# A change to a kernel

A Trainium2 kernel in Tile for eight cores. Each change is traced through the code before it is run; then its result is given, and at the end why.

## The inputs

From the reference program:

~~~python
kernel_name = 'mk_adj_resnorm_d4_adj_r2_e7fe7d'
~~~

The reference program's inputs, by name, type and shape, before any split over the cores:

~~~text
x: bfloat16 [2048, 256]
adj: bfloat16 [2048, 2048]
L0_gnn_W_sa: bfloat16 [256, 256]
L0_gnn_a_sa: bfloat16 [1, 512]
L0_gnn_W_gcnb: bfloat16 [256, 256]
L0_gnn_b_gcnb: bfloat16 [256]
L0_gnn_Wa: bfloat16 [1, 512]
L0_gnn_ba: bfloat16 [1]
L0_gnn_Wb: bfloat16 [1, 512]
L0_gnn_bb: bfloat16 [1]
L1_gnn_W: bfloat16 [8, 256, 32]
L1_gnn_b: bfloat16 [8, 32]
L2_gnn_W: bfloat16 [256, 256]
L2_gnn_b: bfloat16 [256]
L3_gnn_W: bfloat16 [256, 256]
L3_gnn_b: bfloat16 [256]
~~~

## The kernel

This version passes the check below.

~~~python
from concourse import bass, mybir
from concourse.masks import make_identity
BF = mybir.dt.bfloat16
F32 = mybir.dt.float32
ALU = mybir.AluOpType
ACT = mybir.ActivationFunctionType
ENG = mybir.EngineType
C8 = ("core_a", "core_b", "hbm")
EPS = 1e-5
CC = 0.01 / 0.99
def input_shard_spec():
    return {"x": (C8, None), "adj": (C8, None)}
def kernel(tc, ins, outs):
    nc = tc.nc
    ins = {k: v[:] for k, v in ins.items()}
    out = outs[0]
    groups = [list(range(8))]
    with tc.sbuf_pool(name="sb", bufs=1) as sb, tc.psum_pool(name="ps", bufs=1) as ps:
        def S(shape, dt, name, **kw):
            return sb.tile(shape, dt, name=name, **kw)
        xg0 = [S([128, 8, 256], BF, f"xg0_{t}") for t in range(2)]
        srg = S([128, 8, 4], F32, "srg")
        xg = [[S([128, 8, 256], BF, f"xg_{l}_{t}") for t in range(2)] for l in range(4)]
        sg = [[S([128, 8, 1], F32, f"sg_{l}_{t}") for t in range(2)] for l in range(3)]
        shared = [a[:] for p in sg for a in p] + [a[:] for a in xg0] + [srg[:]] + [a[:] for p in xg for a in p]
        ones = S([128, 128], BF, "ones")
        nc.vector.memset(ones[:], 1.0)
        nc.scalar.preload_act_table_set("exp_and_others")
        epst = S([128, 1], F32, "epst")
        nc.vector.memset(epst[:], EPS)
        dge = S([128, 1], F32, "dge")
        nc.vector.memset(dge[:], 1e-8)
        mhalf = S([128, 1], F32, "mhalf")
        nc.vector.memset(mhalf[:], -0.5)
        x_own = S([128, 2, 256], BF, "x_own")
        nc.sync.dma_start(out=x_own[:], in_=ins["x"].rearrange("(t p) d -> p t d", p=128))
        wsa = S([128, 2, 256], BF, "wsa")
        nc.sync.dma_start(out=wsa[:], in_=ins["L0_gnn_W_sa"].rearrange("(h p) e -> p h e", p=128))
        a_row = S([1, 512], BF, "a_row")
        nc.scalar.dma_start(out=a_row[:], in_=ins["L0_gnn_a_sa"])
        wrow = S([8, 128], BF, "wrow")
        adjn = [S([128, 2, 512], BF, f"adjn{g}") for g in range(4)]
        adj_v = ins["adj"].rearrange("(t p) m -> p t m", p=128)
        def adj_ld(eng, g):
            eng.dma_start(out=adjn[g][:], in_=adj_v[:, :, g * 512 : (g + 1) * 512])
        adj_ld(nc.sync, 0)
        adj_ld(nc.sync, 1)
        adj_ld(nc.sync, 2)
        bab = S([128, 2], BF, "bab")
        babf = S([128, 2], F32, "babf")
        wg = S([128, 2, 258], BF, "wg")
        bg = S([128, 256], BF, "bg")
        w1 = S([128, 2, 256], BF, "w1")
        w2n = S([128, 2, 256], BF, "w2n")
        w3n = S([128, 2, 256], BF, "w3n")
        b1 = S([128, 256], BF, "b1")
        b2 = S([128, 256], BF, "b2")
        b3 = S([128, 256], BF, "b3")
        ident = S([128, 128], BF, "ident")
        make_identity(nc, ident[:])
        EN = {ENG.PE, ENG.DVE, ENG.Activation, ENG.Pool, ENG.SP}
        with tc.collective(replica_groups=groups, shared_outs=shared, sems=17) as cc, tc.manual_schedule(engines=EN):
            sems = list(cc.sems)
            def bcast(i, dst, src, pat):
                inc = cc.remote_dma_broadcast_einops(dst, src, remote_sem=sems[i], repeat=pat)
                cc.wait_inc(sems[i], inc, acquire=[dst])
            dmy = ps.tile([128, 512], F32, name="dmy", tag="dmy", bufs=1)
            def warm(n, dst=dmy):
                for _ in range(n):
                    nc.tensor.matmul(dst[:], lhsT=ones[:, 0:128], rhs=ones[:, 0:1].to_broadcast([128, 512]), start=True, stop=True, skip_group_check=True)
            def PT(shape, dt, name, tag, bufs):
                return ps.tile(shape, dt, name=name, tag=tag, bufs=bufs)
            aT = S([128, 16, 256], BF, "aT")
            tps = []
            def adj_t(g):
                tp = PT([128, 4, 256], BF, "tp", "tp", 2)
                tps.append(tp)
                for j in range(4):
                    for t in range(2):
                        nc.tensor.transpose(tp[:, j, t * 128 : (t + 1) * 128], adjn[g][:, t, j * 128 : (j + 1) * 128], ident[:])
            def adj_c(eng, g):
                (nc.scalar.copy if eng else nc.vector.tensor_copy)(aT[:, g * 4 : g * 4 + 4, :], tps[g][:])
            warm(5)
            a_ps = PT([128, 512], F32, "a_ps", "y", 2)
            nc.tensor.matmul(a_ps[:], lhsT=ones[0:1, 0:128], rhs=a_row[:], start=True, stop=True)
            xT_ps = PT([128, 2, 256], BF, "xT_ps", "acc1", 1)
            for t in range(2):
                for h in range(2):
                    nc.tensor.transpose(xT_ps[:, h, t * 128 : (t + 1) * 128], x_own[:, t, h * 128 : (h + 1) * 128], ident[:])
            xT = S([128, 2, 256], BF, "xT")
            nc.scalar.copy(xT[:], xT_ps[:])
            bcast(1, xg0[0][:], x_own[:, 0, :], "R p d -> S p R d")
            vf = S([128, 2, 2], F32, "vf")
            junk = S([128, 256], F32, "junk")
            vc = S([128, 2, 1], BF, "vc")
            vl = S([128, 2, 128], BF, "vl")
            def vec(s):
                for h in range(2):
                    nc.vector.scalar_tensor_tensor(
                        out=junk[:], in0=wsa[:, h, :], scalar=1.0, in1=a_ps[:, (1 - s) * 256 : (2 - s) * 256],
                        op0=ALU.mult, op1=ALU.mult, accum_out=vf[:, h, s : s + 1],
                    )
            vec(0)
            nc.vector.tensor_copy(vc[:], vf[:, :, 0:1])
            warm(1)
            adj_t(0)
            sr_ps = PT([128, 2], F32, "sr_ps", "y", 2)
            k = 0
            for t in range(2):
                for h in range(2):
                    nc.tensor.matmul(sr_ps[:, t : t + 1], lhsT=xT[:, h, t * 128 : (t + 1) * 128], rhs=vc[:, h, :], start=(k == 0), stop=(k == 3), skip_group_check=True)
                    k += 1
            sr = S([128, 2, 2], F32, "sr")
            nc.scalar.activation(sr[:, 1, :], sr_ps[:], ACT.Exp, scale=-0.01)
            nc.scalar.activation(sr[:, 0, :], sr_ps[:], ACT.Copy, scale=-1.0)
            adj_ld(nc.scalar, 3)
            bcast(0, srg[:], sr[:].rearrange("p a t -> p (a t)"), "R p f -> S p R f")
            bcast(2, xg0[1][:], x_own[:, 1, :], "R p d -> S p R d")
            nc.gpsimd.memset(wrow[0:1, 0:1], 0.0)
            nc.sync.dma_start(out=wrow[0:4, :], in_=ins["L0_gnn_Wa"].rearrange("o (k p) -> (o k) p", p=128))
            nc.sync.dma_start(out=wrow[4:8, :], in_=ins["L0_gnn_Wb"].rearrange("o (k p) -> (o k) p", p=128))
            nc.sync.dma_start(out=wg[:, :, 0:256], in_=ins["L0_gnn_W_gcnb"].rearrange("(h p) e -> p h e", p=128))
            nc.sync.dma_start(out=bg[:], in_=ins["L0_gnn_b_gcnb"].partition_broadcast(128))
            nc.sync.dma_start(out=bab[:, 0:1], in_=ins["L0_gnn_ba"].partition_broadcast(128))
            nc.sync.dma_start(out=bab[:, 1:2], in_=ins["L0_gnn_bb"].partition_broadcast(128))
            for h in range(2):
                nc.sync.dma_start(out=w1[:, h].rearrange("p (h e) -> p h e", h=8), in_=ins["L1_gnn_W"].rearrange("h (k p) e -> k p h e", p=128)[h])
            nc.sync.dma_start(out=b1[:], in_=ins["L1_gnn_b"].rearrange("h e -> (h e)").partition_broadcast(128))
            nc.sync.dma_start(out=w2n[:], in_=ins["L2_gnn_W"].rearrange("(h p) e -> p h e", p=128))
            nc.sync.dma_start(out=w3n[:], in_=ins["L3_gnn_W"].rearrange("(h p) e -> p h e", p=128))
            nc.sync.dma_start(out=b2[:], in_=ins["L2_gnn_b"].partition_broadcast(128))
            nc.sync.dma_start(out=b3[:], in_=ins["L3_gnn_b"].partition_broadcast(128))
            vec(1)
            adj_c(0, 0)
            for h in range(2):
                nc.vector.tensor_scalar(vl[:, h, :], ones[:, 0:128], vf[:, h, 1:2], None, op0=ALU.mult)
            adj_t(1)
            adj_c(1, 1)
            sl_ps = PT([128, 256], F32, "sl_ps", "sl", 1)
            for h in range(2):
                nc.tensor.matmul(sl_ps[:], lhsT=vl[:, h, :], rhs=xT[:, h, :], start=(h == 0), stop=(h == 1))
            accA = [PT([128, 264], F32, f"accA{t}", f"acc{t}", 1) for t in range(2)]
            lhs0 = lambda kk: xg0[kk // 8][:, kk % 8, :]
            def mm(acc, lhs, rhsT, t, ks, first, last):
                for i, (kk, c) in enumerate(ks):
                    for h in range(2):
                        nc.tensor.matmul(
                            acc[:, h * 128 : (h + 1) * 128], lhsT=lhs(kk)[:, h * 128 : (h + 1) * 128], rhs=rhsT[:, c, t * 128 : (t + 1) * 128],
                            start=(first and i == 0 and h == 0), stop=(last and i == len(ks) - 1 and h == 1), skip_group_check=True,
                        )
            KS = [[(t2 * 8 + r, r * 2 + t2) for r in range(8)] for t2 in range(2)]
            for t in range(2):
                mm(accA[t], lhs0, aT, t, KS[0][:2], True, False)
            for t in range(2):
                mm(accA[t], lhs0, aT, t, KS[0][2:4], False, False)
            adj_t(2)
            for t in range(2):
                mm(accA[t], lhs0, aT, t, KS[1][:4], False, False)
            dg_ps = PT([128, 4], F32, "dg_ps", "dmy", 1)
            def degrees(a, b):
                for kk in range(a, b):
                    for t in range(2):
                        nc.tensor.matmul(
                            dg_ps[:, t : t + 1], lhsT=aT[:, kk, t * 128 : (t + 1) * 128], rhs=ones[:, 0:1],
                            start=(t == 0 and kk == 0), stop=False, skip_group_check=True,
                        )
            degrees(0, 8)
            adj_t(3)
            wr_ps = PT([128, 8], BF, "wr_ps", "y", 2)
            nc.tensor.transpose(wr_ps[:], wrow[:], ident[0:8, 0:8])
            vx = S([128, 2, 3], BF, "vx")
            tab = S([128, 2, 2], F32, "tab")
            epn = S([128, 2], F32, "epn")
            eT = S([128, 16, 256], BF, "eT")
            qm = S([128, 16, 256], BF, "qm")
            ex = S([128, 16, 256], BF, "ex")
            def e_exp(g):
                for kk in range(g * 4, g * 4 + 4):
                    nc.scalar.activation(ex[:, kk, :], sl_ps[:], ACT.Exp, scale=-0.99, bias=srg[:, kk // 2, kk % 2 : kk % 2 + 1])
            def e_qm(g):
                for kk in range(g * 4, g * 4 + 4):
                    nc.vector.tensor_scalar(qm[:, kk, :], aT[:, kk, :], 0.0, srg[:, kk // 2, 2 + kk % 2 : 3 + kk % 2], op0=ALU.not_equal, op1=ALU.mult)
            def e_min(g):
                a, b = g * 4, g * 4 + 4
                nc.vector.tensor_tensor(eT[:, a:b, :], ex[:, a:b, :], qm[:, a:b, :], op=ALU.min)
            for g in range(4):
                e_exp(g)
            e_qm(0)
            adj_c(0, 2)
            e_qm(1)
            e_qm(2)
            adj_c(0, 3)
            wrs = S([128, 8], BF, "wrs")
            nc.vector.tensor_copy(wrs[:], wr_ps[:])
            wv = wrs[:].rearrange("p (w k) -> p k w", w=2)
            for h in range(2):
                nc.gpsimd.tensor_copy(vx[:, h, 0:2], wv[:, 2 + h])
                nc.gpsimd.tensor_copy(wg[:, h, 256:258], wv[:, h])
            nc.gpsimd.tensor_copy(vx[:, :, 2:3], vf[:, :, 1:2])
            nc.gpsimd.tensor_copy(babf[:], bab[:])
            e_min(1)
            e_min(0)
            for t in range(2):
                mm(accA[t], lhs0, aT, t, KS[0][4:6] + KS[1][4:6], False, False)
            for t in range(2):
                mm(accA[t], lhs0, aT, t, KS[0][6:] + KS[1][6:], False, True)
            def evac(eng, acc, name):
                s = S([128, 256], BF, name, tag="accs", bufs=4)
                if eng == 0:
                    nc.vector.tensor_copy(s[:], acc[:, 0:256])
                else:
                    nc.scalar.copy(s[:], acc[:, 0:256])
                return s
            KN = [(t2 * 8 + r, r * 2 + t2) for r in range(8) for t2 in range(2)]
            sm_ps = PT([128, 2, 3], F32, "sm_ps", "y", 2)
            k = 0
            for t in range(2):
                for h in range(2):
                    nc.tensor.matmul(sm_ps[:, t, :], lhsT=xT[:, h, t * 128 : (t + 1) * 128], rhs=vx[:, h, :], start=(k == 0), stop=(k == 3), skip_group_check=True)
                    k += 1
            sA = [evac(t, accA[t], f"sA{t}") for t in range(2)]
            e_qm(3)
            nc.vector.tensor_tensor(tab[:], sm_ps[:, :, 0:2], babf[:].unsqueeze(1).to_broadcast([128, 2, 2]), op=ALU.add)
            nc.scalar.activation(epn[:], sm_ps[:, :, 2], ACT.Exp, scale=0.01)
            e_min(2)
            e_min(3)
            dgm = S([128, 4], F32, "dgm")
            deg = dgm[:, 0:2]
            bst = S([128, 6], F32, "bst")
            bmv = S([128, 2], F32, "bmv")
            epd = S([128, 2], F32, "epd")
            nc.gpsimd.tensor_scalar(epn[:], epn[:], EPS, None, op0=ALU.mult)
            tb = S([128, 2, 256], F32, "tb")
            att = S([128, 2, 2], F32, "att")
            cst = S([128, 2, 2], F32, "cst")
            rc0 = S([128, 2], F32, "rc0")
            yb = [None, None]
            def post_a(t):
                yb[t] = PT([128, 258], F32, f"yb{t}", "y", 2)
                for h in range(2):
                    nc.tensor.matmul(yb[t][:], lhsT=sA[t][:, h * 128 : (h + 1) * 128], rhs=wg[:, h, :], start=(h == 0), stop=False, skip_group_check=True)
                nc.tensor.matmul(yb[t][:, 0:256], lhsT=ident[:], rhs=bg[:], start=False, stop=True, skip_group_check=True)
            def gate():
                for t in range(2):
                    nc.vector.tensor_tensor(cst[:, t, :], yb[t][:, 256:258], tab[:, t, :], op=ALU.add)
                w_mean(0, 0, 0)
                nc.scalar.activation(att[:], cst[:], ACT.Tanh, scale=0.5)
                nc.vector.tensor_scalar(cst[:], att[:], 0.5, 0.5, op0=ALU.mult, op1=ALU.add)
                nc.vector.reciprocal(rc0[:], cst[:, :, 0])
            def tbs(t):
                nc.scalar.activation(tb[:, t, :], yb[t][:, 0:256], ACT.Copy, scale=cst[:, t, 1:2])
            wn = [w2n, w3n]
            wnc = [S([128, 2, 256], BF, f"wnc{i}") for i in range(2)]
            wst = S([128, 4, 6], F32, "wst")
            wmv = S([128, 4, 2], F32, "wmv")
            def w_mean(step, i, h):
                j = 2 * i + h
                if step == 0:
                    nc.vector.bn_stats(wst[:, j, :], wn[i][:, h, :])
                elif step == 1:
                    nc.vector.bn_aggr(wmv[:, j, :], wst[:, j, :])
                else:
                    (nc.vector if i else nc.gpsimd).tensor_scalar(wnc[i][:, h, :], wn[i][:, h, :], wmv[:, j, 0:1], None, op0=ALU.subtract)
            accE = [PT([128, 264], F32, f"accE{t}", f"acc{t}", 1) for t in range(2)]
            mm(accE[0], lhs0, eT, 0, KN[:8], True, False)
            post_a(0)
            post_a(1)
            gate()
            tbs(0)
            w_mean(0, 0, 1)
            w_mean(0, 1, 0)
            mm(accE[0], lhs0, eT, 0, KN[8:], False, True)
            sE = [None, None]
            sE[0] = evac(1, accE[0], "sE0")
            tbs(1)
            dn_ps = PT([128, 2], F32, "dn_ps", "tp", 2)
            ca = S([128, 2], F32, "ca")
            def den(t):
                for kk, c in KN:
                    nc.tensor.matmul(dn_ps[:, t : t + 1], lhsT=eT[:, c, t * 128 : (t + 1) * 128], rhs=ones[:, 0:1], start=(t == 0 and c == 0), stop=(t == 1 and c == 15), skip_group_check=True)
                nc.vector.tensor_scalar(ca[:, t : t + 1], dn_ps[:, t : t + 1], epn[:, t : t + 1], rc0[:, t : t + 1], op0=ALU.add, op1=ALU.mult)
                if t == 0:
                    w_mean(1, 0, 0)
                    w_mean(1, 0, 1)
                nc.vector.reciprocal(ca[:, t : t + 1], ca[:, t : t + 1])
            den(0)
            w_mean(2, 0, 0)
            mm(accE[1], lhs0, eT, 1, KN[:2], True, False)
            ya = [None, None]
            z = [S([128, 256], F32, f"z{t}") for t in range(2)]
            th = [S([128, 256], F32, f"th{t}") for t in range(2)]
            u0 = [S([128, 256], BF, f"u0_{t}") for t in range(2)]
            def send(l, t, u):
                bcast(3 + 2 * l + t, xg[l][t][:], u[:], "R p d -> S p R d")
            def send_s(l, t, sc):
                bcast(11 + 2 * l + t, sg[l][t][:], sc[:], "R p f -> S p R f")
            onesd = S([128, 128], BF, "onesd")
            nc.gpsimd.memset(onesd[:], -1.0 / 256)
            w1c = S([128, 2, 256], BF, "w1c")
            wT = [S([128, 2, 256], BF, f"wT{i}") for i in range(2)]
            wp = PT([128, 2, 2, 256], BF, "wp", "sl", 1)
            def w_t(i):
                for oh in range(2):
                    for ih in range(2):
                        nc.tensor.transpose(wp[:, i, ih, oh * 128 : (oh + 1) * 128], wnc[i][:, oh, ih * 128 : (ih + 1) * 128], ident[:])
            dst_wc = []
            def center(src, dst, tag, bufs):
                wc = PT([128, 2, 256], F32, "wc", tag, bufs)
                dst_wc.append((dst, wc))
                for h in range(2):
                    nc.tensor.matmul(wc[:, h, :], lhsT=ident[:], rhs=src(h), start=(h == 0), stop=False, skip_group_check=True)
                    for h2 in range(2):
                        nc.tensor.matmul(wc[:, h, :], lhsT=onesd[:], rhs=src(h2), start=False, stop=(h == 1 and h2 == 1), skip_group_check=True)
            lnd = S([128, 2], F32, "lnd")
            lpd = S([128, 2], F32, "lpd")
            sqd = S([128, 2], F32, "sqd")
            def post_e(t):
                ya[t] = PT([128, 256], F32, f"ya{t}", "y", 2)
                for h in range(2):
                    nc.tensor.matmul(ya[t][:], lhsT=sE[t][:, h * 128 : (h + 1) * 128], rhs=wsa[:, h, :], start=(h == 0), stop=(h == 1))
                nc.vector.scalar_tensor_tensor(out=z[t][:], in0=ya[t][:], scalar=ca[:, t : t + 1], in1=tb[:, t, :], op0=ALU.mult, op1=ALU.add)
                nc.scalar.activation(th[t][:], z[t][:], ACT.Tanh, scale=0.5)
            def ln0(t):
                nc.vector.scalar_tensor_tensor(out=u0[t][:], in0=th[t][:], scalar=0.5, in1=x_own[:, t, :], op0=ALU.mult, op1=ALU.add)
                send(0, t, u0[t])
            mv = [[S([128, 2], F32, f"mv{l}_{t}") for t in range(2)] for l in range(4)]
            rs = [[S([128, 1], F32, f"rs{l}_{t}") for t in range(2)] for l in range(4)]
            aS = [S([128, 8, 256], BF, f"aS{t}") for t in range(2)]
            def sc_pool(l, t, r, n):
                hs = slice(n * 128, (n + 1) * 128)
                nc.gpsimd.tensor_scalar(aS[t][:, r, hs], aT[:, 2 * r + t, hs], sg[l - 1][t][:, r, :], None, op0=ALU.mult)
            def sc1(l, t, r):
                if l != 2 and (t, r) == (1, 6):
                    for n in range(2 if l == 3 else 1):
                        sc_pool(l, t, r, n)
                elif r % 4 == 3:
                    nc.scalar.activation(aS[t][:, r, :], aT[:, 2 * r + t, :], ACT.Copy, scale=sg[l - 1][t][:, r, :])
                else:
                    nc.vector.tensor_scalar(aS[t][:, r, :], aT[:, 2 * r + t, :], sg[l - 1][t][:, r, :], None, op0=ALU.mult)
            def scale_a(l, t, ra, rb):
                for r in range(ra, rb):
                    sc1(l, t, r)
            def stats(l, t, src):
                st = S([128, 6], F32, f"st{l}_{t}")
                nc.vector.bn_stats(st[:], src)
                if l in (0, 2) and t == 1:
                    sc1(l + 1, 0, 1 - l // 2)
                nc.vector.bn_aggr(mv[l][t][:], st[:])
            def rstd0(t):
                vv = S([128, 1], F32, f"vv{t}")
                if t == 0:
                    nc.vector.tensor_scalar(vv[:], mv[0][t][:, 1:2], EPS, None, op0=ALU.add)
                    nc.gpsimd.tensor_tensor(rs[0][t][:], vv[:], mhalf[:], op=ALU.pow)
                else:
                    nc.scalar.activation(vv[:], mv[0][t][:, 1:2], ACT.Ln, bias=epst[:])
                    nc.scalar.activation(rs[0][t][:], vv[:], ACT.Exp, scale=-0.5)
                send_s(0, t, rs[0][t])
            post_e(0)
            w_mean(0, 1, 1)
            w_mean(1, 1, 0)
            w_mean(1, 1, 1)
            mm(accE[1], lhs0, eT, 1, KN[2:], False, True)
            ln0(0)
            sE[1] = evac(1, accE[1], "sE1")
            stats(0, 0, u0[0][:])
            den(1)
            rstd0(0)
            w_mean(2, 0, 1)
            post_e(1)
            w_mean(2, 1, 0)
            w_mean(2, 1, 1)
            ln0(1)
            sc1(1, 0, 0)
            nc.scalar.preload_act_table_set("natural_log_exp_and_others")
            stats(0, 1, u0[1][:])
            rstd0(1)
            center(lambda h: w1[:, h, :], w1c, "tp", 2)
            degrees(8, 16)
            for ih in range(2):
                for oh in range(2):
                    nc.tensor.matmul(
                        dg_ps[:, 2 + ih : 3 + ih], lhsT=wnc[1][:, oh, ih * 128 : (ih + 1) * 128], rhs=onesd[:, 0:1],
                        start=False, stop=(ih == 1 and oh == 1), skip_group_check=True,
                    )
            w_t(1)
            bb = [[b1, b1], [S([128, 256], F32, f"bb2_{t}") for t in range(2)], [S([128, 256], F32, f"bb3_{t}") for t in range(2)]]
            def neg_mean(eng, t):
                eng.tensor_scalar(nmr[t][:], mv[2][t][:, 0:1], rsl[t][:], -1.0, op0=ALU.mult, op1=ALU.mult)
            nmr = [S([128, 1], F32, f"nmr{t}") for t in range(2)]
            def resid(l, t, u, sc, split=False):
                tmp = S([128, 256], F32, f"tmp{l}_{t}")
                if l == 3:
                    nc.scalar.activation(tmp[:], u, ACT.Identity, scale=sc[:], bias=nmr[t][:])
                else:
                    nc.vector.tensor_scalar(tmp[:], u, mv[l - 1][t][:, 0:1], sc[:], op0=ALU.subtract, op1=ALU.mult)
                return tmp if split else resid_b(l, t, tmp)
            def resid_b(l, t, tmp):
                rr = S([128, 256], BF, f"r{l}_{t}")
                nc.gpsimd.tensor_tensor(rr[:], tmp[:], bb[l - 1][t][:], op=ALU.add)
                return rr
            uu, rsl = u0, rs[0]
            for l in range(1, 4):
                cur = xg[l - 1]
                yprev = y if l > 1 else None
                acc = [PT([128, 264], F32, f"acc{l}_{t}", f"acc{t}", 1) for t in range(2)]
                y = [PT([128, 256], F32, f"yy{l}_{t}", "y", 2) for t in range(2)] if l < 3 else [a[:, 0:256] for a in acc]
                def mml(n, t, rs_, first, last):
                    for i, r in enumerate(rs_):
                        if l == 3:
                            nc.tensor.matmul(
                                y[n], lhsT=aS[t][:, r, n * 128 : (n + 1) * 128], rhs=cur[t][:, r, :],
                                start=(first and i == 0), stop=(last and i == len(rs_) - 1), skip_group_check=True,
                            )
                            continue
                        for h in range(2):
                            nc.tensor.matmul(
                                acc[n][:, h * 128 : (h + 1) * 128], lhsT=cur[t][:, r, h * 128 : (h + 1) * 128], rhs=aS[t][:, r, n * 128 : (n + 1) * 128],
                                start=(first and i == 0 and h == 0), stop=(last and i == len(rs_) - 1 and h == 1), skip_group_check=True,
                            )
                RO = [0, 1, 2, 4, 5, 6, 3, 7]
                rr = [None, None]
                scale_a(l, 0, (2, 0, 1)[l - 1], 8)
                src = [v[:] for v in uu] if l < 3 else [v[:] for v in yprev]
                if l < 3:
                    rr[0] = resid(l, 0, src[0], rsl[0], split=(l == 1))
                else:
                    rr[0] = rr3
                    neg_mean(nc.vector, 1)
                if l == 1:
                    w_t(0)
                    nc.vector.tensor_copy(wT[0][:], wp[:, 0])
                scale_a(l, 1, 0, 8)
                if l == 1:
                    rr[0] = resid_b(l, 0, rr[0])
                    sc_pool(l, 1, 6, 1)
                    nc.scalar.copy(w1c[:], dst_wc[0][1][:])
                if l != 2:
                    rr[1] = resid(l, 1, src[1], rsl[1])
                if l == 1:
                    nc.vector.tensor_copy(dgm[:], dg_ps[:])
                    nc.vector.tensor_scalar(epd[:], deg[:], 1e-8, EPS, op0=ALU.add, op1=ALU.mult)
                    for h in range(2):
                        nc.vector.tensor_scalar(wT[1][:, h, :], wp[:, 1, h], dgm[:, 2 + h : 3 + h], None, op0=ALU.add)
                    nc.gpsimd.tensor_scalar(bb[1][0][:], b2[:], deg[:, 0:1], None, op0=ALU.mult)
                def ident_r(t):
                    nc.tensor.matmul(y[t][:], lhsT=ident[:], rhs=rr[t][:], start=(l < 3), stop=False, skip_group_check=True)
                if l < 3:
                    for i, r in enumerate(RO):
                        for n in range(2):
                            mml(n, 0, [r], i == 0, False)
                else:
                    for i, r in enumerate(RO):
                        for n in range(2 if i < 5 else 1):
                            mml(n, 0, [r], i == 0, False)
                        if r == 3:
                            ident_r(0)
                def wmm(t, s):
                    if t == 0:
                        ident_r(t)
                    for h in range(2):
                        rhs = w1c[:, h, :] if l == 1 else wT[l - 2][:, h, :]
                        nc.tensor.matmul(y[t][:], lhsT=s[:, h * 128 : (h + 1) * 128], rhs=rhs, start=False, stop=(h == 1), skip_group_check=True)
                def rT_in(t):
                    for h in range(2):
                        nc.tensor.transpose(rT_ps[t][:, h], rr[t][:, h * 128 : (h + 1) * 128], ident[:])
                    (nc.scalar.copy if t else nc.vector.tensor_copy)(rT[t][:], rT_ps[t])
                def v_r(t):
                    for h in range(2):
                        nc.tensor.matmul(vp[t][:], lhsT=rT[t][:, h, :], rhs=wT[1][:, h, :], start=(h == 0), stop=False, skip_group_check=True)
                def v_s(t, s):
                    for h in range(2):
                        nc.tensor.matmul(vp[t][:], lhsT=s[:, h * 128 : (h + 1) * 128], rhs=w23[:, h, :], start=False, stop=(h == 1), skip_group_check=True)
                if l == 2:
                    rT_all = PT([128, 2, 2, 128], BF, "rT_all", "sl", 1)
                    rT_ps = [rT_all[:, t] for t in range(2)]
                    rT = [S([128, 2, 128], BF, f"rT{t}") for t in range(2)]
                    vp = [PT([128, 256], F32, f"vp{t}", "tp", 2) for t in range(2)]
                    rT_in(0)
                    rr[1] = resid(l, 1, src[1], rsl[1])
                    nc.vector.bn_stats(bst[:], b3[:])
                    nc.vector.bn_aggr(bmv[:], bst[:])
                    for t in range(2):
                        nc.gpsimd.tensor_scalar(bb[2][t][:], b3[:], bmv[:, 0:1], sqd[:, t : t + 1], op0=ALU.subtract, op1=ALU.mult)
                lv = [S([128, 1], F32, f"lv{l}_{t}") for t in range(2)]
                un = [S([128, 256], BF, f"u{l}_{t}") for t in range(2)]
                rq = [S([128, 1], F32, f"rq{t}") for t in range(2)] if l == 2 else rs[l]
                def ev(t):
                    nc.scalar.copy(un[t][:], y[t][:] if l == 1 else vp[t][:])
                    send(l, t, un[t])
                def rstd(t):
                    nc.scalar.activation(lv[t][:], mv[l][t][:, 1:2], ACT.Ln, bias=epst[:] if l < 3 else epd[:, t : t + 1])
                    nc.scalar.activation(rs[l][t][:], lv[t][:], ACT.Exp, scale=-0.5, bias=lnd[:, t : t + 1] if l == 2 else 0.0)
                    if l < 3:
                        send_s(l, t, rs[l][t])
                def rstd_q(t):
                    nc.scalar.activation(rq[t][:], lv[t][:], ACT.Exp, scale=-0.5, bias=lpd[:, t : t + 1])
                def fin(t):
                    nc.vector.tensor_scalar(un[t][:], y[t][:], rs[l][t][:], None, op0=ALU.mult)
                    send(l, t, un[t])
                if l == 3:
                    R1 = [0, 1, 3, 2, 6, 4, 7, 5]
                    mml(0, 1, R1, False, True)
                    mml(1, 0, RO[5:], False, False)
                    mml(1, 1, R1[:6], False, False)
                    ident_r(1)
                    mml(1, 1, R1[6:], False, True)
                else:
                    R1 = [0, 1, 3, 2, 4, 7, 5, 6] if l == 1 else RO
                    mml(0, 1, R1, False, True)
                if l < 3:
                    s0 = evac(1, acc[0], f"s{l}_0")
                if l == 2:
                    v_r(0)
                if l < 3:
                    mml(1, 1, R1[: 3 if l == 2 else 4], False, False)
                    if l == 2:
                        v_s(0, s0)
                    wmm(0, s0)
                    if l == 2:
                        ev(0)
                        rT_in(1)
                        mml(1, 1, R1[3:4], False, False)
                    mml(1, 1, R1[4:7], False, False)
                    mml(1, 1, R1[7:], False, True)
                    if l == 2:
                        v_r(1)
                    ident_r(1)
                if l < 3:
                    if l == 1:
                        ev(0)
                    if l == 1:
                        nc.scalar.activation(lnd[:], deg[:], ACT.Ln, bias=dge[:])
                        s1 = evac(1, acc[1], f"s{l}_1")
                        nc.gpsimd.tensor_scalar(bb[1][1][:], b2[:], deg[:, 1:2], None, op0=ALU.mult)
                    stats(l, 0, un[0][:] if l == 1 else y[0][:])
                    if l == 2:
                        rstd(0)
                        rstd_q(0)
                        rsl = rq
                        neg_mean(nc.gpsimd, 0)
                        s1 = evac(0, acc[1], f"s{l}_1")
                    if l == 2:
                        v_s(1, s1)
                    wmm(1, s1)
                    if l == 1:
                        rstd(0)
                    ev(1)
                    if l == 2:
                        rr3 = resid(3, 0, y[0][:], rq[0])
                    if l == 1:
                        w23 = S([128, 2, 256], BF, "w23")
                        gp = PT([128, 2, 256], F32, "gp", "tp", 2)
                        for ih in range(2):
                            for oh in range(2):
                                nc.tensor.matmul(
                                    gp[:, ih, :], lhsT=wnc[0][:, oh, ih * 128 : (ih + 1) * 128], rhs=wT[1][:, oh, :],
                                    start=(ih == 0 and oh == 0), stop=(ih == 1 and oh == 1), skip_group_check=True,
                                )
                        nc.scalar.copy(w23[:], gp[:])
                        nc.scalar.activation(sqd[:], lnd[:], ACT.Exp, scale=0.5)
                    stats(l, 1, un[1][:] if l == 1 else y[1][:])
                    rstd(1)
                    if l == 2:
                        rstd_q(1)
                    if l == 1:
                        nc.gpsimd.tensor_scalar(lpd[:], lnd[:], 0.5, None, op0=ALU.mult)
                        nc.gpsimd.tensor_scalar(lnd[:], lnd[:], -0.5, None, op0=ALU.mult)
                    warm(3 - l, PT([128, 512], F32, "dmy2", "dmy", 1))
                else:
                    for t in range(2):
                        nc.scalar.activation(junk[:], y[t][:], ACT.Square, scale=1.0 / 16, accum_out=mv[l][t][:, 1:2])
                        rstd(t)
                        fin(t)
                uu, rsl = un, rq
        ov = out.rearrange("(r t p) d -> t p r d", t=2, p=128)
        for t in range(2):
            nc.sync.dma_start(out=ov[t], in_=xg[3][t][:])
~~~

## The check

Each version is built for the chip and then run in the instruction-level simulator with its race detector on. The run must end, and the outputs must be finite and agree with the reference within bounds. A version can fail by a data race, a semaphore race, a deadlock, NaN or inf, wrong values, a read of memory that it has not written, or a refusal by the build. The simulator fills memory that was never written with NaN and refuses most reads of bytes that still belong to an earlier tile. Tile gives a tile its slot at its first write; tiles of one tag take their slots in the order in which the code first writes them, while other ready work may be reordered; a deadlock over slots is found when the kernel is built.

## Change 1, to the kernel above

~~~diff
--- before.py
+++ after.py
@@ -28,6 +28,10 @@
         nc.scalar.preload_act_table_set("exp_and_others")
         epst = S([128, 1], F32, "epst")
         nc.vector.memset(epst[:], EPS)
+        eps4 = S([128, 1], F32, "eps4")
+        nc.vector.memset(eps4[:], 4 * EPS)
+        four = S([128, 1], BF, "four")
+        nc.vector.memset(four[:], 4.0)
         dge = S([128, 1], F32, "dge")
         nc.vector.memset(dge[:], 1e-8)
         mhalf = S([128, 1], F32, "mhalf")
@@ -164,10 +168,13 @@
                             dg_ps[:, t : t + 1], lhsT=aT[:, kk, t * 128 : (t + 1) * 128], rhs=ones[:, 0:1],
                             start=(t == 0 and kk == 0), stop=False, skip_group_check=True,
                         )
-            degrees(0, 8)
+            mm(accA[0], lhs0, aT, 0, KS[0][4:6] + KS[1][4:6], False, False)
             adj_t(3)
             wr_ps = PT([128, 8], BF, "wr_ps", "y", 2)
             nc.tensor.transpose(wr_ps[:], wrow[:], ident[0:8, 0:8])
+            mm(accA[1], lhs0, aT, 1, KS[0][4:6] + KS[1][4:6], False, False)
+            accE = [PT([128, 264], F32, f"accE{t}", "tp", 2) for t in range(2)]
+            KN = [(t2 * 8 + r, r * 2 + t2) for r in range(8) for t2 in range(2)]
             vx = S([128, 2, 3], BF, "vx")
             tab = S([128, 2, 2], F32, "tab")
             epn = S([128, 2], F32, "epn")
@@ -186,9 +193,10 @@
             for g in range(4):
                 e_exp(g)
             e_qm(0)
+            e_qm(1)
             adj_c(0, 2)
-            e_qm(1)
             e_qm(2)
+            e_min(0)
             adj_c(0, 3)
             wrs = S([128, 8], BF, "wrs")
             nc.vector.tensor_copy(wrs[:], wr_ps[:])
@@ -198,10 +206,12 @@
                 nc.gpsimd.tensor_copy(wg[:, h, 256:258], wv[:, h])
             nc.gpsimd.tensor_copy(vx[:, :, 2:3], vf[:, :, 1:2])
             nc.gpsimd.tensor_copy(babf[:], bab[:])
+            x2 = S([128, 2, 256], BF, "x2")
+            for t in range(2):
+                nc.gpsimd.tensor_scalar(x2[:, t, :], x_own[:, t, :], 2.0, None, op0=ALU.mult)
+            e_qm(3)
             e_min(1)
-            e_min(0)
-            for t in range(2):
-                mm(accA[t], lhs0, aT, t, KS[0][4:6] + KS[1][4:6], False, False)
+            mm(accE[0], lhs0, eT, 0, KN[:4], True, False)
             for t in range(2):
                 mm(accA[t], lhs0, aT, t, KS[0][6:] + KS[1][6:], False, True)
             def evac(eng, acc, name):
@@ -211,7 +221,6 @@
                 else:
                     nc.scalar.copy(s[:], acc[:, 0:256])
                 return s
-            KN = [(t2 * 8 + r, r * 2 + t2) for r in range(8) for t2 in range(2)]
             sm_ps = PT([128, 2, 3], F32, "sm_ps", "y", 2)
             k = 0
             for t in range(2):
@@ -219,7 +228,6 @@
                     nc.tensor.matmul(sm_ps[:, t, :], lhsT=xT[:, h, t * 128 : (t + 1) * 128], rhs=vx[:, h, :], start=(k == 0), stop=(k == 3), skip_group_check=True)
                     k += 1
             sA = [evac(t, accA[t], f"sA{t}") for t in range(2)]
-            e_qm(3)
             nc.vector.tensor_tensor(tab[:], sm_ps[:, :, 0:2], babf[:].unsqueeze(1).to_broadcast([128, 2, 2]), op=ALU.add)
             nc.scalar.activation(epn[:], sm_ps[:, :, 2], ACT.Exp, scale=0.01)
             e_min(2)
@@ -229,8 +237,8 @@
             bst = S([128, 6], F32, "bst")
             bmv = S([128, 2], F32, "bmv")
             epd = S([128, 2], F32, "epd")
-            nc.gpsimd.tensor_scalar(epn[:], epn[:], EPS, None, op0=ALU.mult)
-            tb = S([128, 2, 256], F32, "tb")
+            nc.gpsimd.tensor_scalar(epn[:], epn[:], 4 * EPS, None, op0=ALU.mult)
+            tb = S([128, 2, 256], BF, "tb")
             att = S([128, 2, 2], F32, "att")
             cst = S([128, 2, 2], F32, "cst")
             rc0 = S([128, 2], F32, "rc0")
@@ -243,12 +251,26 @@
             def gate():
                 for t in range(2):
                     nc.vector.tensor_tensor(cst[:, t, :], yb[t][:, 256:258], tab[:, t, :], op=ALU.add)
-                w_mean(0, 0, 0)
+                w_mean(0, 0, 1)
                 nc.scalar.activation(att[:], cst[:], ACT.Tanh, scale=0.5)
-                nc.vector.tensor_scalar(cst[:], att[:], 0.5, 0.5, op0=ALU.mult, op1=ALU.add)
+                nc.vector.tensor_scalar(cst[:], att[:], 1.0, 1e-9, op0=ALU.add, op1=ALU.max)
                 nc.vector.reciprocal(rc0[:], cst[:, :, 0])
+            dn_ps = PT([128, 2], F32, "dn_ps", "sl", 1)
+            dinv = S([128, 2], F32, "dinv")
+            ca = S([128, 2], F32, "ca")
+            sc = S([128, 2], F32, "sc")
+            def den(t, a, b):
+                for kk, c in KN[a:b]:
+                    nc.tensor.matmul(dn_ps[:, t : t + 1], lhsT=eT[:, c, t * 128 : (t + 1) * 128], rhs=four[:], start=(t == 0 and c == 0), stop=(t == 1 and c == 15), skip_group_check=True)
+            def gate_den(t):
+                nc.vector.tensor_scalar(dinv[:, t : t + 1], dn_ps[:, t : t + 1], epn[:, t : t + 1], rc0[:, t : t + 1], op0=ALU.add, op1=ALU.mult)
+                nc.vector.tensor_scalar(sc[:, t : t + 1], dinv[:, t : t + 1], cst[:, t, 1:2], 0.25, op0=ALU.mult, op1=ALU.mult)
+                nc.vector.reciprocal(ca[:, t : t + 1], dinv[:, t : t + 1])
             def tbs(t):
-                nc.scalar.activation(tb[:, t, :], yb[t][:, 0:256], ACT.Copy, scale=cst[:, t, 1:2])
+                if t == 0:
+                    nc.vector.tensor_scalar(tb[:, t, :], yb[t][:, 0:256], sc[:, t : t + 1], None, op0=ALU.mult)
+                else:
+                    nc.scalar.activation(tb[:, t, :], yb[t][:, 0:256], ACT.Copy, scale=sc[:, t : t + 1])
             wn = [w2n, w3n]
             wnc = [S([128, 2, 256], BF, f"wnc{i}") for i in range(2)]
             wst = S([128, 4, 6], F32, "wst")
@@ -261,34 +283,30 @@
                     nc.vector.bn_aggr(wmv[:, j, :], wst[:, j, :])
                 else:
                     (nc.vector if i else nc.gpsimd).tensor_scalar(wnc[i][:, h, :], wn[i][:, h, :], wmv[:, j, 0:1], None, op0=ALU.subtract)
-            accE = [PT([128, 264], F32, f"accE{t}", f"acc{t}", 1) for t in range(2)]
-            mm(accE[0], lhs0, eT, 0, KN[:8], True, False)
+            mm(accE[0], lhs0, eT, 0, KN[4:8], False, False)
+            for t in range(2):
+                den(t, 0, 8)
             post_a(0)
             post_a(1)
+            w_mean(0, 0, 0)
             gate()
+            mm(accE[0], lhs0, eT, 0, KN[8:12], False, False)
+            den(0, 8, 16)
+            mm(accE[0], lhs0, eT, 0, KN[12:], False, True)
+            den(1, 8, 16)
+            sE = [None, None]
+            gate_den(0)
             tbs(0)
-            w_mean(0, 0, 1)
+            sE[0] = evac(1, accE[0], "sE0")
+            gate_den(1)
+            tbs(1)
             w_mean(0, 1, 0)
-            mm(accE[0], lhs0, eT, 0, KN[8:], False, True)
-            sE = [None, None]
-            sE[0] = evac(1, accE[0], "sE0")
-            tbs(1)
-            dn_ps = PT([128, 2], F32, "dn_ps", "tp", 2)
-            ca = S([128, 2], F32, "ca")
-            def den(t):
-                for kk, c in KN:
-                    nc.tensor.matmul(dn_ps[:, t : t + 1], lhsT=eT[:, c, t * 128 : (t + 1) * 128], rhs=ones[:, 0:1], start=(t == 0 and c == 0), stop=(t == 1 and c == 15), skip_group_check=True)
-                nc.vector.tensor_scalar(ca[:, t : t + 1], dn_ps[:, t : t + 1], epn[:, t : t + 1], rc0[:, t : t + 1], op0=ALU.add, op1=ALU.mult)
-                if t == 0:
-                    w_mean(1, 0, 0)
-                    w_mean(1, 0, 1)
-                nc.vector.reciprocal(ca[:, t : t + 1], ca[:, t : t + 1])
-            den(0)
+            w_mean(1, 0, 0)
+            w_mean(1, 0, 1)
             w_mean(2, 0, 0)
-            mm(accE[1], lhs0, eT, 1, KN[:2], True, False)
+            mm(accE[1], lhs0, eT, 1, KN[:5], True, False)
             ya = [None, None]
-            z = [S([128, 256], F32, f"z{t}") for t in range(2)]
-            th = [S([128, 256], F32, f"th{t}") for t in range(2)]
+            th = [S([128, 256], BF, f"th{t}") for t in range(2)]
             u0 = [S([128, 256], BF, f"u0_{t}") for t in range(2)]
             def send(l, t, u):
                 bcast(3 + 2 * l + t, xg[l][t][:], u[:], "R p d -> S p R d")
@@ -315,13 +333,13 @@
             lpd = S([128, 2], F32, "lpd")
             sqd = S([128, 2], F32, "sqd")
             def post_e(t):
-                ya[t] = PT([128, 256], F32, f"ya{t}", "y", 2)
-                for h in range(2):
-                    nc.tensor.matmul(ya[t][:], lhsT=sE[t][:, h * 128 : (h + 1) * 128], rhs=wsa[:, h, :], start=(h == 0), stop=(h == 1))
-                nc.vector.scalar_tensor_tensor(out=z[t][:], in0=ya[t][:], scalar=ca[:, t : t + 1], in1=tb[:, t, :], op0=ALU.mult, op1=ALU.add)
-                nc.scalar.activation(th[t][:], z[t][:], ACT.Tanh, scale=0.5)
+                ya[t] = PT([128, 256], F32, f"ya{t}", f"acc{t}", 1)
+                for h in range(2):
+                    nc.tensor.matmul(ya[t][:], lhsT=sE[t][:, h * 128 : (h + 1) * 128], rhs=wsa[:, h, :], start=(h == 0), stop=False, skip_group_check=True)
+                nc.tensor.matmul(ya[t][:], lhsT=ident[:], rhs=tb[:, t, :], start=False, stop=True, skip_group_check=True)
+                nc.scalar.activation(th[t][:], ya[t][:], ACT.Tanh, scale=ca[:, t : t + 1])
             def ln0(t):
-                nc.vector.scalar_tensor_tensor(out=u0[t][:], in0=th[t][:], scalar=0.5, in1=x_own[:, t, :], op0=ALU.mult, op1=ALU.add)
+                nc.vector.tensor_tensor(u0[t][:], th[t][:], x2[:, t, :], op=ALU.add)
                 send(0, t, u0[t])
             mv = [[S([128, 2], F32, f"mv{l}_{t}") for t in range(2)] for l in range(4)]
             rs = [[S([128, 1], F32, f"rs{l}_{t}") for t in range(2)] for l in range(4)]
@@ -349,21 +367,21 @@
             def rstd0(t):
                 vv = S([128, 1], F32, f"vv{t}")
                 if t == 0:
-                    nc.vector.tensor_scalar(vv[:], mv[0][t][:, 1:2], EPS, None, op0=ALU.add)
+                    nc.vector.tensor_scalar(vv[:], mv[0][t][:, 1:2], 4 * EPS, None, op0=ALU.add)
                     nc.gpsimd.tensor_tensor(rs[0][t][:], vv[:], mhalf[:], op=ALU.pow)
                 else:
-                    nc.scalar.activation(vv[:], mv[0][t][:, 1:2], ACT.Ln, bias=epst[:])
+                    nc.scalar.activation(vv[:], mv[0][t][:, 1:2], ACT.Ln, bias=eps4[:])
                     nc.scalar.activation(rs[0][t][:], vv[:], ACT.Exp, scale=-0.5)
                 send_s(0, t, rs[0][t])
             post_e(0)
             w_mean(0, 1, 1)
             w_mean(1, 1, 0)
             w_mean(1, 1, 1)
-            mm(accE[1], lhs0, eT, 1, KN[2:], False, True)
+            mm(accE[1], lhs0, eT, 1, KN[5:], False, True)
             ln0(0)
             sE[1] = evac(1, accE[1], "sE1")
             stats(0, 0, u0[0][:])
-            den(1)
+            degrees(0, 8)
             rstd0(0)
             w_mean(2, 0, 1)
             post_e(1)
~~~

### Trace

1. Hunks, in order.
 - `eps4` [128,1] F32 and `four` [128,1] BF: new constants, each with a memset.
 - At the old `degrees(0, 8)`: now `mm(accA[0], ..., KS[0][4:6] + KS[1][4:6])`. After the `wr_ps` transpose: the same for `accA[1]`. `accE` moves from tags acc0/acc1 to tag "tp"; `KN` is defined here.
 - DVE order: `e_qm(1)` goes before `adj_c(0, 2)`, `e_min(0)` before `adj_c(0, 3)`, and `e_qm(3)` goes earlier. GpSimd writes the new `x2`.
 - The old `mm(accA[t], ... [4:6])` pair is removed; `mm(accE[0], KN[:4])` takes its place.
 - `epn` is scaled by `4 * EPS`; `tb` becomes BF.
 - `gate`, the split `den`, `gate_den`, `tbs`: `dn_ps` moves to tag "sl"; `dinv` and `sc` are new.
 - `accE[0]` is summed in pieces 4:8, 8:12, 12:16; `accE[1]` splits at 5.
 - `post_e`: `ya` moves to acc0/acc1 and gains an identity matmul of `tb`; `z` goes. `ln0` adds `x2`; `rstd0` uses 4 EPS.
 - `degrees(0, 8)` replaces the old `den(1)` call.

2. Constants. `four` and `eps4` are memset on DVE before any use, on their own bytes. 4.0 is exact in BF. Legal.

3. The moved accA matmuls. Which `aT` columns do they read? `KS[t2]` is `(t2 * 8 + r, r * 2 + t2)`. For r=4,5 and t2=0 the pairs are (4,8), (5,10); for t2=1 they are (12,9), (13,11). In `mm`, `rhs=rhsT[:, c, t * 128 : (t + 1) * 128]` with `rhsT` = `aT`, so columns 8, 10, 9, 11 are read: the whole of group 2.

4. Who writes `aT[:, 8:12, :]`? Only `adj_c(·, 2)`, through `aT[:, g * 4 : g * 4 + 4, :]`. The printed calls are `adj_c(0, 0)` (0 to 3), `adj_c(1, 1)` (4 to 7), `adj_c(0, 2)` (8 to 11) and `adj_c(0, 3)` (12 to 15). `adj_t(2)` stands before the moved matmul, but it writes only the PSUM tile `tps[2]`; it does not touch `aT`.

5. Where does `adj_c(0, 2)` stand in the new text? The order is: `adj_t(2)`; `mm` with `KS[1][:4]` (c = 1,3,5,7); the `degrees` definition; `mm(accA[0], lhs0, aT, 0, KS[0][4:6] + KS[1][4:6], ...)`; `adj_t(3)`; `wr_ps`; `mm(accA[1], ...)`; the `e_*` definitions; the `e_exp` loop; `e_qm(0)`; `e_qm(1)`; and only then `adj_c(0, 2)`. So both moved matmuls are traced ahead of the sole writer.

6. Could the dependency tracker still put the copy first? Read-after-write edges come from accesses already recorded. At the trace of this read nothing has written columns 8 to 11, so no edge from a producer exists. The later `adj_c(0, 2)` instead gets a write-after-read edge from these matmuls: the copy must wait for the read. The wrong order is thus enforced on every schedule, and it is not a race.

7. Earlier matmuls by hand, for contrast. First trip `KS[0][:2]`: c = 0, 2, group 0, copied by `adj_c(0, 0)`. Middle `KS[0][2:4]`: c = 4, 6, group 1, `adj_c(1, 1)`. Then `KS[1][:4]`: c = 1,3,5,7. All stand after their copies. In the old text the [4:6] matmuls stood after `adj_c(0, 3)`. Only the move breaks this.

8. What lies in those bytes? `aT` comes from `S(...)` in a pool with `bufs=1` under its own name, which is its own tag. No earlier tile of that tag occupied the bytes, so they are never-written memory, filled with NaN. The first moved matmul streams c=8 as rhs; if that read were let through, NaN would enter the columns of `accA[0]` that it writes. `sA`, `yb` and everything after would carry it.

9. The other places. Tag "tp", two slots: tp0 to tp3, then `accE[0]`, `accE[1]`, `wc`, `gp`, `vp`. `accE[0]`'s first write needs tile tp2 released by `adj_c(0, 2)` on DVE; `accE[1]` needs tp3 released by `adj_c(0, 3)`. Neither copy waits on a later PE instruction, so no cycle shows.

10. `mm(accE[0], KN[:4])` reads eT columns 0 to 3, from `e_min(0)`, which is earlier; `KN[4:8]` reads 4 to 7, from `e_min(1)`. `KN[8:]` needs `e_min(2)` and `e_min(3)`, both traced before. `e_qm(3)` reads aT 12 to 15 after `adj_c(0, 3)`. These close.

11. `dn_ps`: start is set only at t=0, c=0, the first matmul issued in that bank. The Trainium skill's PSUM page says `first_mm` clears the bank's written bits over its quadrants, so column 1's first matmul overwrites and later ones add. `den(0,8,16)` resumes without a start. On tag "sl", `sl_ps` is last read by `e_exp(3)`, earlier; `wp` is first written after `gate_den(1)`.

12. Arithmetic. With gate values 1+tanh, dinv = (4·den + 4·EPS·exp)/(1+tanh), so `ca` is half the former one. `sc` = dinv·cst1/4, and multiplied by `ca` gives (1+tanh)/4, half the former gate. Tanh therefore sees the former 0.5·z. `u0` = 2x + th is twice the old value, and variance grows by 4, matched by 4 EPS. Consistent.

13. `ya[t]` on acc0/acc1 follows `accA[t]`, whose reader `evac(t, accA[t], ...)` is earlier; `acc1_t` follows `ya[t]`'s Tanh read. `degrees(0, 8)` still starts `dg_ps` before `degrees(8, 16)`. `x2` is written on GpSimd from SBUF, legal, before `ln0`. Quiet.

14. Weighing. The remaining edits hang together; one fault is certain on every schedule: `mm(accA[0], ..., KS[0][4:6] + KS[1][4:6])` reads `aT[:, 8:12, :]` before any instruction has written it. It is met as a read of unwritten memory at that matmul. Since such bytes hold NaN, a report in the form of NaN is the closest rival. The forecast is an unwritten read, with failure nearly sure.

Verdict before the run: it reads memory that it has not written, or goes out of bounds (chance of passing: 3 in 100).

### Result

The version read memory that it had not written, or went out of bounds.

~~~text
concourse.bass_interp.WorkerFailure: Worker process crashed during simulation: 1 (exit code 1), 2 (exit code 1), 5 (exit code 1), 6 (exit code 1), 7 (exit code 1), 8 (exit code 1)
Worker 1 raised RuntimeError: Attempt to read data for sbuf tensor aT_165 (id: 48) accessed memory that's uninitialized
(The other workers' errors are in this exception's `raised`, and on stderr.)
~~~

## Trying a fix

Steps 3 to 6 found this fault: the message's `aT_165` (id 48) is `aT`, whose columns 8 to 11 both moved `accA` matmuls read before `adj_c(0, 2)` is traced. Tracing both matmuls after that copy, with the work between them, keeps the changed PE and DVE orders.

~~~diff
--- before.py
+++ after.py
@@ -169,9 +169,4 @@
                             start=(t == 0 and kk == 0), stop=False, skip_group_check=True,
                         )
-            mm(accA[0], lhs0, aT, 0, KS[0][4:6] + KS[1][4:6], False, False)
-            adj_t(3)
-            wr_ps = PT([128, 8], BF, "wr_ps", "y", 2)
-            nc.tensor.transpose(wr_ps[:], wrow[:], ident[0:8, 0:8])
-            mm(accA[1], lhs0, aT, 1, KS[0][4:6] + KS[1][4:6], False, False)
             accE = [PT([128, 264], F32, f"accE{t}", "tp", 2) for t in range(2)]
             KN = [(t2 * 8 + r, r * 2 + t2) for r in range(8) for t2 in range(2)]
@@ -196,4 +191,9 @@
             e_qm(1)
             adj_c(0, 2)
+            mm(accA[0], lhs0, aT, 0, KS[0][4:6] + KS[1][4:6], False, False)
+            adj_t(3)
+            wr_ps = PT([128, 8], BF, "wr_ps", "y", 2)
+            nc.tensor.transpose(wr_ps[:], wrow[:], ident[0:8, 0:8])
+            mm(accA[1], lhs0, aT, 1, KS[0][4:6] + KS[1][4:6], False, False)
             e_qm(2)
             e_min(0)
~~~

Both matmuls now follow the only writer of `aT[:, 8:12, :]`, so they wait for it. PE newly waits for DVE there, but the copy needs only `adj_t(2)` and earlier work, so no cycle arises. `adj_t(3)` still precedes `adj_c(0, 3)`, and `wr_ps` its reader. No tile is added. A second fault in the new gate arithmetic or the "tp" and "sl" slots could have been hidden, though a recount finds none. Chance of passing: 90 in 100.

The patched version passed the check.

The run confirms that the reads of columns 8 to 11 pass once traced after `adj_c(0, 2)`; the patched version was not run on a chip. The patch cures the fault and keeps the changed PE and DVE orders. `adj_t(3)`, which does not need that copy, now sits on PE behind a matmul that waits for it. Tracing `adj_t(3)` and the `wr_ps` transpose before both calls would avoid this, untested.

## Why change 1 failed

The deciding rule is that Tile builds its order from accesses already traced, so a read traced before its writer gets no edge from it. That unwritten reads are refused comes from the message.

In the first kernel these matmuls stood after `adj_c(0, 3)`, and that position protected them.

A chip would be harmed too (not run): the matmuls would add products of whatever SBUF held to `accA`, and the code lets the copy come only afterwards.

The trace in hindsight. Steps 4 to 6 decided it.

Step 9 holds. In the failing version, the PE instructions that `adj_c(0, 2)` and `adj_c(0, 3)` wait on are all traced before the first write of `accE[0]`, and none of them waits on either copy. In the patched version the moved matmuls wait on `adj_c(0, 2)`, which needs nothing from PE later than `adj_t(2)`, so there is still no cycle.

The result settles the doubt in step 14 between an unwritten read and NaN. The patched version keeps the tag moves and the rescaling of steps 9 to 13.

To carry over. When a matmul is moved earlier in Tile code, map its index list to the columns it reads and check that the copy writing each column is still traced before it; a transpose into PSUM does not fill the SBUF tile.
